# A change to a kernel

A Trainium2 kernel in Tile for eight cores. Each change is traced through the code before it is run; then its result is given, and at the end why.

## The inputs

From the reference program:

~~~python
kernel_name = 'mk_vit_tower_d1_tok_img1024_r4_361add'
~~~

The reference program's inputs, by name, type and shape, before any split over the cores:

~~~text
x: bfloat16 [16, 1, 1024, 256]
L0_tok_W1: bfloat16 [256, 128]
L0_tok_b1: bfloat16 [128]
L0_tok_W2: bfloat16 [128, 1]
L0_tok_b2: bfloat16 [1]
L0_attn_W_k: bfloat16 [256, 256]
L0_attn_W_v: bfloat16 [256, 256]
L0_attn_W_q: bfloat16 [256, 256]
L0_ffn_W1: bfloat16 [8, 1024, 256]
L0_ffn_b1: bfloat16 [8, 1024]
L0_ffn_W2: bfloat16 [8, 256, 1024]
L0_ffn_b2: bfloat16 [8, 256]
~~~

## The kernel

This version passes the check below.

~~~python
import concourse.bass as bass
import concourse.tile as tile
from concourse import mybir
from concourse.libnrt import PhysicalAddress, get_dma_mask_from_physical, logical_to_physical_core_id
from concourse.masks import make_identity
F32 = mybir.dt.float32
BF = mybir.dt.bfloat16
AF = mybir.ActivationFunctionType
OP = mybir.AluOpType
ET = mybir.EngineType
T = 16
D = 256
NH = 16
HW = 1024
def input_shard_spec():
    c = ("core_a", "core_b", "hbm")
    return {
        "x": (None, None, c, None),
        "L0_ffn_W1": (c, None, None),
        "L0_ffn_b1": (c, None),
        "L0_ffn_W2": (c, None, None),
        "L0_ffn_b2": (c, None),
    }
def kernel(tc, ins, outs):
    nc = tc.nc
    x = ins["x"]
    out = outs[0]
    PE, ACT, DVE, POOL = nc.tensor, nc.scalar, nc.vector, nc.gpsimd
    BATCHES = [(0, 3), (3, 6), (6, 9), (9, 11), (11, 12), (12, 13), (13, 14), (14, 15), (15, 16)]
    GROUPS = [(0, 2), (2, 4), (4, 6), (6, 8), (8, 10), (10, 12), (12, 14), (14, 15), (15, 16)]
    from contextlib import ExitStack
    with ExitStack() as es:
        es.enter_context(nc.allow_low_precision(reason="bf16 state and activations"))
        cp = es.enter_context(tc.sbuf_pool(name="const", bufs=1))
        sp = es.enter_context(tc.sbuf_pool(name="state", bufs=2))
        wp = es.enter_context(tc.sbuf_pool(name="work", bufs=2))
        xs = cp.tile([128, T, D], BF, name="xs")
        xv = x[:, 0, :, :].rearrange("t b d -> b t d")
        wn = cp.tile([128, 3, 2, D], BF, name="wn")
        w1 = cp.tile([128, 8, D], BF, name="w1")
        w2 = cp.tile([128, 2, 1024], BF, name="w2")
        b1 = cp.tile([128, 8], BF, name="b1")
        b2 = cp.tile([1, D], BF, name="b2")
        def ldx(eng, i):
            eng.dma_start(out=xs[:, 4 * i:4 * i + 4, :], in_=xv[:, 4 * i:4 * i + 4, :])
        def ldw(eng, i):
            nm = ("L0_attn_W_k", "L0_attn_W_q", "L0_attn_W_v")[i]
            eng.dma_start(out=wn[:, i], in_=ins[nm][:, :].rearrange("(c p) d -> p c d", p=128))
        ident = cp.tile([128, 128], BF, name="ident")
        nident = cp.tile([128, 128], BF, name="nident")
        eps = cp.tile([128, 1], F32, name="eps")
        sel = cp.tile([128, 128], BF, name="sel")
        mhalf = cp.tile([128, 4], F32, name="mhalf")
        scr = cp.tile([128, 1], F32, name="scr")
        wT = cp.tile([128, 2, 3 * D], BF, name="wT")
        xnT = cp.tile([128, 2, T * 128], BF, name="xnT")
        cdiag = cp.tile([128, 128], BF, name="cdiag")
        coff = cp.tile([128, 128], BF, name="coff")
        dg = cp.tile([128, T, 128], BF, name="dg")
        sd = cp.tile([128, T], F32, name="sd")
        wr = cp.tile([128, 2, 3 * D], BF, name="wr")
        qs = cp.tile([128, T, D], BF, name="qs")
        kn = cp.tile([128, T, D], BF, name="kn")
        mg = cp.tile([128, 3 * D], BF, name="mg")
        mall = cp.tile([128, 8, 3 * D], BF, name="mall")
        ybuf = cp.tile([128, T, D], BF, name="ybuf")
        xT = ybuf[:].rearrange("p t d -> p (t d)").rearrange("p (k b) -> p k b", k=2)
        recv = cp.tile([128, 7, T, D], BF, name="recv")
        hbuf = cp.tile([128, T, D], BF, name="hbuf")
        st = cp.tile([128, T, 6], F32, name="st")
        mv = cp.tile([128, T, 2], F32, name="mv")
        rs = cp.tile([128, T], F32, name="rs")
        ks = cp.tile([128, T, 32], F32, name="ks")
        st2 = cp.tile([128, T, 6], F32, name="st2")
        mv2 = cp.tile([128, T, 2], F32, name="mv2")
        ve2 = cp.tile([128, T], F32, name="ve2")
        rs2 = cp.tile([128, T], F32, name="rs2")
        nb2 = cp.tile([128, T], F32, name="nb2")
        w2T = cp.tile([128, 8, D], BF, name="w2T")
        kb = cp.tile([128, T, D], BF, name="kb")
        kr = cp.tile([128, T, 32], BF, name="kr")
        clo = cp.tile([1, D], BF, name="clo")
        groups = [list(range(8))]
        es.enter_context(tc.manual_schedule(engines={ET.PE, ET.Activation, ET.DVE, ET.Pool}))
        for i in range(2):
            nc.sync.dma_start(out=xs[:, 2 * i:2 * i + 2, :], in_=xv[:, 2 * i:2 * i + 2, :])
        ldw(nc.scalar, 0)
        ldx(nc.scalar, 1)
        ldx(nc.sync, 2)
        ldw(nc.sync, 2)
        ldx(nc.sync, 3)
        ldw(nc.sync, 1)
        nc.sync.dma_start(out=w2[:], in_=ins["L0_ffn_W2"][0].rearrange("(c p) o -> p c o", p=128))
        nc.sync.dma_start(out=w1[:], in_=ins["L0_ffn_W1"][0].rearrange("(c p) d -> p c d", p=128))
        nc.sync.dma_start(out=b1[:], in_=ins["L0_ffn_b1"][0].rearrange("(c p) -> p c", p=128))
        nc.sync.dma_start(out=b2[:], in_=ins["L0_ffn_b2"][:, :])
        DVE.memset(eps[:], 1e-5)
        ACT.activation(scr[:], eps[:], AF.Sqrt)
        make_identity(nc, ident[:])
        DVE.tensor_scalar(nident[:], ident[:], -1.0, None, OP.mult)
        POOL.memset(coff[:], -1.0 / D)
        DVE.tensor_tensor(cdiag[:], ident[:], coff[:], OP.add)
        POOL.memset(sel[:], 0.0)
        POOL.memset(sel[0:2, :], 1.0)
        POOL.memset(mhalf[:], -0.5)
        POOL.memset(mg[:, 2 * D:], 0.0)
        def recipk(b):
            kf = ks[:, 4 * b:4 * b + 4, :].rearrange("p t n -> p (t n)")
            DVE.scalar_tensor_tensor(ks[:, 4 * b:4 * b + 4, :], sd[:, 4 * b:4 * b + 4].unsqueeze(2).broadcast_to([128, 4, 32]), 1e-6, ks[:, 4 * b:4 * b + 4, :], OP.mult, OP.add)
            DVE.reciprocal(kr[:, 4 * b:4 * b + 4, :].rearrange("p t n -> p (t n)"), kf)
        def knmul(b):
            DVE.tensor_tensor(
                kn[:, 4 * b:4 * b + 4, :].rearrange("p t (c j n) -> p (t c) j n", c=2, j=8),
                kb[:, 4 * b:4 * b + 4, :].rearrange("p t (c j n) -> p (t c) j n", c=2, j=8),
                kr[:, 4 * b:4 * b + 4, :].rearrange("p t (c n) -> p (t c) n", c=2).unsqueeze(2).broadcast_to([128, 8, 8, NH]),
                OP.mult)
        def diag(t, eng):
            if eng is POOL:
                POOL.tensor_tensor(dg[:, t, :], ident[:], rs[:, t:t + 1].broadcast_to([128, 128]), OP.mult)
            else:
                DVE.tensor_scalar(dg[:, t, :], ident[:], rs[:, t:t + 1], None, OP.mult)
        def strans(u, pt):
            for i in range(2):
                t = 2 * u + i
                for kc in range(2):
                    PE.matmul(pt[:, i, kc, :], xs[:, t, kc * 128:(kc + 1) * 128], dg[:, t, :], start=(i == 0 and kc == 0), stop=True, skip_group_check=True)
        def scopy(u, pt, eng):
            o_ = xnT[:, :, 2 * u * 128:(2 * u + 2) * 128].rearrange("p k (i b) -> p i k b", i=2)
            (ACT.copy if eng is ACT else DVE.tensor_copy)(o_, pt)
        with tc.psum_pool(name="ps0", bufs=2) as p0:
            POOLSQ = (0, 1, 3, 4)
            ACTSQ = (2, 5, 7)
            pks = {}
            sqs = {}
            wps = {}
            def wtr(m):
                wps[m] = p0.tile([128, 2, 2, 128], BF, name="pt", bufs=3)
                for kc in range(2):
                    for c in range(2):
                        PE.transpose(wps[m][:, kc, c, :], wn[:, m, c, kc * 128:(kc + 1) * 128], ident[:])
            def wcp(m, kc, eng):
                o_ = wr[:, kc, m * D:(m + 1) * D].rearrange("p (c j n) -> p c j n", c=2, j=8)
                i_ = wps[m][:, kc].rearrange("p c (n j) -> p c j n", j=8)
                (ACT.copy if eng is ACT else DVE.tensor_copy)(o_, i_)
            def wcen(m):
                p = p0.tile([128, 2, D], F32, name="pk", bufs=4)
                for kc in range(2):
                    for k2 in range(2):
                        PE.matmul(p[:, kc, :], (cdiag if k2 == kc else coff)[:], wr[:, k2, m * D:(m + 1) * D], start=k2 == 0, stop=k2 == 1)
                wps[m] = p
            def wfin(m):
                ACT.copy(wT[:, :, m * D:(m + 1) * D], wps[m][:])
            def m_trans0(u):
                p = p0.tile([128, 2, 2, 128], BF, name="pt", bufs=3)
                for c in range(2):
                    for hc in range(2):
                        PE.transpose(p[:, c, hc, :], w2[:, hc, (2 * u + c) * 128:(2 * u + c + 1) * 128], ident[:])
                wps[10 + u] = p
            def m_tcopy0(u):
                ACT.copy(w2T[:, 2 * u:2 * u + 2, :].rearrange("p c (h o) -> p c h o", h=2), wps[10 + u][:])
            def stats(u):
                for t in (2 * u, 2 * u + 1):
                    DVE.bn_stats(st[:, t, :], xs[:, t, :])
            def aggr(u):
                for t in (2 * u, 2 * u + 1):
                    DVE.bn_aggr(mv[:, t, :], st[:, t, :])
            def stdv(b):
                ACT.activation(sd[:, 4 * b:4 * b + 4], mv[:, 4 * b:4 * b + 4, 1], AF.Sqrt, bias=eps[:, 0:1])
            pts0 = {}
            def xtr(u):
                pts0[u] = p0.tile([128, 2, 2, 128], BF, name="pt", bufs=3)
                for i in range(2):
                    for kc in range(2):
                        PE.transpose(pts0[u][:, i, kc, :], xs[:, 2 * u + i, kc * 128:(kc + 1) * 128], ident[:])
            def xcp(u, eng):
                o_ = xT[:, :, 2 * u * 128:(2 * u + 2) * 128].rearrange("p k (i b) -> p i k b", i=2)
                (ACT.copy if eng is ACT else DVE.tensor_copy)(o_, pts0[u][:])
            def kproj(u):
                pk = p0.tile([128, 2, D], F32, name="pk", bufs=4)
                for i in range(2):
                    t = 2 * u + i
                    for kc in range(2):
                        PE.matmul(pk[:, i, :], xT[:, kc, t * 128:(t + 1) * 128], wT[:, kc, 0:D], start=kc == 0, stop=kc == 1)
                pks[u] = pk
            def kcopy(u):
                ACT.copy(kb[:, 2 * u:2 * u + 2, :], pks[u][:])
                sqs[u] = hbuf[:, 2 * u:2 * u + 2, :]
                kv = kb[:, 2 * u:2 * u + 2, :]
                if u in ACTSQ:
                    ACT.activation(sqs[u], pks[u][:], AF.Square)
                else:
                    if u in POOLSQ:
                        POOL.tensor_tensor(sqs[u], kv, kv, OP.mult)
            def dsq(u):
                kv = kb[:, 2 * u:2 * u + 2, :]
                DVE.tensor_tensor(sqs[u], kv, kv, OP.mult)
            kps = {}
            def kred(b):
                kp = p0.tile([128, 128], F32, name="kp", bufs=1)
                for i in range(2):
                    sv = sqs[2 * b + i].rearrange("p t (c j n) -> p j t c n", c=2, j=8)
                    for j in range(8):
                        PE.matmul(kp[:, i * 64:(i + 1) * 64].rearrange("p (t c n) -> p t c n", t=2, c=2), ident[:], sv[:, j], start=j == 0 and i == 0, stop=j == 7, skip_group_check=True)
                kps[b] = kp
            def ksqrt(b):
                ACT.activation(ks[:, 4 * b:4 * b + 4, :].rearrange("p t n -> p (t n)"), kps[b][:], AF.Sqrt)
            warm = p0.tile([128, 512], F32, name="kp", bufs=1)
            def fill(n):
                for i in range(n):
                    PE.matmul(warm[:, 0:128], ident[:], nident[:], start=True, stop=True, skip_group_check=True)
            fill(14)
            xtr(0)
            stats(0)
            xcp(0, DVE)
            wtr(0)
            wcp(0, 0, ACT)
            wcp(0, 1, DVE)
            xtr(1)
            fill(2)
            xcp(1, DVE)
            wcen(0)
            wfin(0)
            aggr(0)
            xtr(2)
            xcp(2, DVE)
            kproj(0)
            kcopy(0)
            stats(1)
            for u in range(1, 8):
                if u + 2 < 8:
                    xtr(u + 2)
                    xcp(u + 2, DVE)
                if u == 2:
                    aggr(1)
                if u == 3:
                    stdv(0)
                kproj(u)
                kcopy(u)
                if u <= 4:
                    stats(u + 1)
                if u == 5:
                    aggr(2)
                    aggr(3)
                    DVE.reciprocal(rs[:, 0:4], sd[:, 0:4])
                    diag(0, DVE)
                    diag(1, DVE)
                if u == 6:
                    stdv(1)
            wtr(2)
            wcp(2, 0, DVE)
            wcp(2, 1, DVE)
            kred(0)
            ksqrt(0)
            px = p0.tile([128, 2, D], F32, name="pk", bufs=4)[:].rearrange("p i (k b) -> p i k b", k=2)
            strans(0, px)
            kred(1)
            ksqrt(1)
            wcen(2)
            wfin(2)
            dsq(6)
            stats(6)
            recipk(0)
            stats(7)
            DVE.reciprocal(rs[:, 4:8], sd[:, 4:8])
            for u in (4, 5, 6, 7):
                aggr(u)
            scopy(0, px, DVE)
            wtr(1)
            kred(2)
            ksqrt(2)
            kred(3)
            ksqrt(3)
            stdv(2)
            stdv(3)
            knmul(0)
            m_trans0(0)
            m_trans0(1)
            for t in range(2, 8):
                diag(t, POOL)
            ACT.activation(scr[:], eps[:], AF.Silu)
            wcp(1, 0, ACT)
            wcp(1, 1, ACT)
            wcen(1)
            wfin(1)
            m_tcopy0(0)
            m_tcopy0(1)
            DVE.reciprocal(rs[:, 8:16], sd[:, 8:16])
            for t in range(8, 16):
                diag(t, POOL)
        p1 = es.enter_context(tc.psum_pool(name="p1", bufs=1))
        S = [None, None]
        Q = {}
        dps = {}
        def bj(ap):
            return ap.rearrange("p (j n) -> p j n", j=8).unsqueeze(2).broadcast_to([128, 8, 8, NH])
        def v4(ap):
            return ap.rearrange("p (j i n) -> p j i n", j=8, i=8)
        def vproj(t):
            for h in range(2):
                d = p1.tile([128, 128], F32, name=f"dps{h}")
                for kc in range(2):
                    PE.matmul(d[:], xnT[:, kc, t * 128:(t + 1) * 128], wT[:, kc, 2 * D + h * 128:2 * D + (h + 1) * 128], start=kc == 0, stop=(kc == 1 and t == 0), skip_group_check=True)
                dps[t, h] = d
        qp = {}
        def qproj(u):
            p = p1.tile([128, 2, D], F32, name="qp")
            for i in range(2):
                t = 2 * u + i
                for kc in range(2):
                    PE.matmul(p[:, i, :], xnT[:, kc, t * 128:(t + 1) * 128], wT[:, kc, D:2 * D], start=kc == 0, stop=kc == 1)
            qp[u] = p
        def qcopy(u):
            ACT.copy(qs[:, 2 * u:2 * u + 2, :], qp[u][:])
        sqp = {}
        sls = {}
        def qred(t, h):
            if h == 0:
                sqp[t] = p1.tile([128, D], F32, name="sqp")
            for j in range(8):
                PE.matmul(sqp[t][:, h * 128:(h + 1) * 128], ident[:], Q[t, h][:, j * 128:(j + 1) * 128], start=(h == 0 and j == 0), stop=j == 7, skip_group_check=True)
        def silu(t):
            sl = wp.tile([128, D], BF, name="sl")
            sc = wp.tile([128, D], BF, name="sc")
            src = sqp[t][:].rearrange("p (c i n) -> p c i n", c=2, i=8)
            ACT.activation(sl[:].rearrange("p (c n i) -> p c i n", c=2, i=8), src, AF.Silu)
            ACT.copy(sc[:].rearrange("p (c n i) -> p c i n", c=2, i=8), src)
            sls[t] = (sl, sc)
        os_ = {}
        def post_o(t):
            os_[t] = wp.tile([128, D], BF, name="o")
            DVE.tensor_tensor(os_[t][:], sls[t][0][:], sls[t][1][:], OP.mult)
        def post_h(t):
            DVE.tensor_tensor(hbuf[:, t, :], os_[t][:], xs[:, t, :], OP.add)
        def post_s(t):
            DVE.bn_stats(st2[:, t, :], hbuf[:, t, :])
        def post_a(t):
            DVE.bn_aggr(mv2[:, t, :], st2[:, t, :])
        def group_of(t):
            for (a, b) in GROUPS:
                if a <= t < b:
                    return a, b
        def post_v(t):
            a, b = group_of(t)
            if t == b - 1:
                DVE.tensor_scalar(ve2[:, a:b], mv2[:, a:b, 1], 1e-5, None, OP.add)
                power(a, b)
        def post_n(t):
            a, b = group_of(t)
            if t == a:
                DVE.scalar_tensor_tensor(nb2[:, a:b], mv2[:, a:b, 0], -1.0, rs2[:, a:b], OP.mult, OP.mult)
        def power(a, b):
            POOL.tensor_tensor(rs2[:, a:b], ve2[:, a:b], mhalf[:, 0:b - a], OP.pow)
        hns = {}
        pts = {}
        hTs = {}
        zs = {}
        def hnorm(t, eng):
            hn = wp.tile([128, D], BF, name="hn")
            if eng is DVE:
                DVE.tensor_scalar(hn[:], hbuf[:, t, :], mv2[:, t, 0:1], rs2[:, t:t + 1], OP.subtract, OP.mult)
            else:
                ACT.activation(hn[:], hbuf[:, t, :], AF.Identity, bias=nb2[:, t:t + 1], scale=rs2[:, t:t + 1])
            hns[t] = hn
        def htrans(t):
            pt = p1.tile([128, 512], F32, name="pt")[:].bitcast(BF).rearrange("p (a k b) -> p a k b", a=4, k=2)
            for kc in range(2):
                PE.transpose(pt[:, 0, kc, :], hns[t][:, kc * 128:(kc + 1) * 128], ident[:])
            pts[t] = pt
        def hcopy(t):
            hT = wp.tile([128, 2, 128], BF, name="hT")
            ACT.copy(hT[:], pts[t][:, 0])
            hTs[t] = hT
        def zmm(t):
            g = t // 2
            z = p1.tile([128, 512], F32, name="z")[:, 0:D]
            PE.matmul(z, ident[:], hbuf[:, t, :], start=True, stop=False)
            PE.matmul(z, sel[:], mall[:, g, 2 * D:], start=False, stop=False)
            for kc in range(2):
                PE.matmul(z, hTs[t][:, kc, :], mall[:, g, kc * D:(kc + 1) * D], start=False, stop=kc == 1)
            zs[t] = z
        def ycopy(t):
            ACT.copy(ybuf[:, t, :], zs[t])
        P = {}
        U = {}
        dd = {}
        A = {}
        def mulP(t, h):
            P[h] = wp.tile([128, HW], BF, name=f"P{h}", bufs=1)
            for c in range(2):
                r = slice(c * 512, (c + 1) * 512)
                k = kn[:, t, h * 128 + c * 64:h * 128 + (c + 1) * 64].rearrange("p (j n) -> p j n", j=4).unsqueeze(2).broadcast_to([128, 4, 8, NH])
                DVE.tensor_tensor(P[h][:, r].rearrange("p (j i n) -> p j i n", j=4, i=8), S[h][:, r].rearrange("p (j i n) -> p j i n", j=4, i=8), k, OP.mult)
        def red(t, h):
            for j in range(8):
                PE.matmul(dps[t, h][:], nident[:], P[h][:, j * 128:(j + 1) * 128], start=False, stop=j == 7, skip_group_check=True)
        def delta(t, h):
            dd[h] = wp.tile([128, 128], BF, name=f"d{h}")
            ACT.copy(dd[h][:], dps[t, h][:])
        def mulU(t, h):
            U[h] = wp.tile([128, HW], BF, name=f"U{h}")
            DVE.tensor_tensor(
                v4(U[h][:]), dd[h][:].rearrange("p (i n) -> p i n", i=8).unsqueeze(1).broadcast_to([128, 8, 8, NH]),
                bj(kn[:, t, h * 128:(h + 1) * 128]), OP.mult)
        def addS():
            for c in range(2):
                A[0, c] = p1.tile([128, 512], F32, name=f"A{c}")
                PE.matmul(A[0, c][:], ident[:], S[0][:, c * 512:(c + 1) * 512], start=True, stop=False)
        def addU():
            for c in range(2):
                PE.matmul(A[0, c][:], ident[:], U[0][:, c * 512:(c + 1) * 512], start=False, stop=True)
        def addV():
            A[1] = wp.tile([128, HW], BF, name="A1")
            DVE.tensor_tensor(A[1][:], S[1][:], U[1][:], OP.add)
        def tanh(t, h):
            Sn = sp.tile([128, HW], BF, name=f"S{h}", bufs=3)
            if t == 0:
                ACT.activation(Sn[:], U[h][:], AF.Tanh)
            elif h == 0:
                for c in range(2):
                    ACT.activation(Sn[:, c * 512:(c + 1) * 512], A[0, c][:], AF.Tanh)
            else:
                for c in range(2):
                    ACT.activation(Sn[:, c * 512:(c + 1) * 512], A[1][:, c * 512:(c + 1) * 512], AF.Tanh)
            S[h] = Ss[t, h] = Sn
        Ss = {}
        def mulQ(t, h, eng):
            Q[t, h] = wp.tile([128, HW], BF, name=f"Q{h}", bufs=3)
            eng.tensor_tensor(v4(Q[t, h][:]), v4(Ss[t, h][:]), bj(qs[:, t, h * 128:(h + 1) * 128]), OP.mult)
        mp = {}
        def m_trans(u):
            p = p1.tile([128, 512], BF, name="z")[:].rearrange("p (c h i) -> p c h i", c=2, h=2)
            for c in range(2):
                for hc in range(2):
                    PE.transpose(p[:, c, hc, :], w2[:, hc, (2 * u + c) * 128:(2 * u + c + 1) * 128], ident[:])
            mp[u] = p
        def m_tcopy(u):
            ACT.copy(w2T[:, 2 * u:2 * u + 2, :].rearrange("p c (h o) -> p c h o", h=2), mp[u])
        def m_mm(hc, half):
            if half == 0:
                mp["m"] = p1.tile([128, 512], F32, name="z")
            for c in range(4 * half, 4 * half + 4):
                PE.matmul(mp["m"][:, 0:D], w1[:, c, hc * 128:(hc + 1) * 128], w2T[:, c, :], start=c == 0, stop=c == 7)
        def m_copy(hc):
            ACT.copy(mg[:, hc * D:(hc + 1) * D], mp["m"][:, 0:D])
        def m_bias():
            mp["b"] = p1.tile([128, 512], F32, name="z")
            for c in range(8):
                PE.matmul(mp["b"][0:1, 0:D], b1[:, c:c + 1], w2T[:, c, :], start=c == 0, stop=False)
            PE.matmul(mp["b"][0:1, 0:D], ident[0:1, 0:1], b2[:], start=False, stop=True)
        def m_bhi():
            ACT.copy(mg[0:1, 2 * D:], mp["b"][0:1, 0:D])
        def m_blo():
            PE.matmul(mp["b"][0:1, 0:D], nident[0:1, 0:1], mg[0:1, 2 * D:], start=False, stop=True, skip_group_check=True)
        def m_blc():
            ACT.copy(clo[:], mp["b"][0:1, 0:D])
            nc.sync.dma_start(out=mg[1:2, 2 * D:], in_=clo[:])
        with tc.collective(replica_groups=groups, shared_outs=[mall[:], recv[:]], sems=1 + len(BATCHES)) as cc:
            def m_send():
                cc.remote_dma_broadcast_einops(mall[:], mg[:], remote_sem=cc.sems[0], repeat="R p f -> S p R f")
                cc.wait_inc(cc.sems[0], 16, acquire=[mall[:]])
            def send(bi):
                t0, t1 = BATCHES[bi]
                sem = cc.sems[1 + bi]
                for arm in tc.SwitchCoreId([ET.Pool, ET.SP], n=256):
                    rank = arm.logical % 8
                    node = arm.node_id_4
                    base = arm.logical - rank
                    phys = [logical_to_physical_core_id(base + r, node) for r in range(8)]
                    if rank != 0:
                        dst = PhysicalAddress.from_phys(phys[0])
                        cc.remote_dma(
                            recv[:, rank - 1, t0:t1, :], ybuf[:, t0:t1, :], remote_sem=sem,
                            pid=dst.pnc, routing_id=dst.rid,
                            dma_engine_mask=get_dma_mask_from_physical(phys[rank], phys[0]))
                    else:
                        inc = sum(bin(get_dma_mask_from_physical(phys[r], phys[0])).count("1") for r in range(1, 8))
                        cc.wait_inc(sem, inc, acquire=[recv[:, :, t0:t1, :]])
                        ov = out[t0:t1].rearrange("t b d -> b t d")
                        nc.sync.dma_start(out=ov[0:128], in_=ybuf[:, t0:t1, :])
                        for t in range(t0, t1):
                            nc.sync.dma_start(out=out[t, 128:].rearrange("(r p) d -> p r d", p=128), in_=recv[:, :, t, :])
            done = [0]
            QDVE = (9,)
            def do_y(u):
                ycopy(u)
                if u == BATCHES[done[0]][1] - 1:
                    send(done[0])
                    done[0] += 1
            def m_all(f, *a):
                return lambda: f(*a)
            pxs = {}
            def early_pe(t):
                pxs[t + 1] = p1.tile([128, 512], F32, name="pt")[:].rearrange("p (i k b) -> p i k b", i=2, k=2)
                strans(t + 1, pxs[t + 1])
                if t > 0:
                    qproj(t)
            EARLY_ACT = {
                0: [m_all(m_tcopy, 2)],
                1: [m_all(m_tcopy, 3)],
                2: [m_all(m_copy, 0)],
                3: [m_all(m_copy, 1)],
                4: [m_all(m_bhi), m_all(m_blo), m_all(m_blc)],
            }
            EARLY_PE = {
                0: [m_all(m_trans, 2)],
                1: [m_all(m_trans, 3)],
                2: [m_all(m_mm, 0, 0), m_all(m_mm, 0, 1)],
                3: [m_all(m_mm, 1, 0), m_all(m_mm, 1, 1)],
                4: [m_all(m_bias)],
            }
            vproj(0)
            qproj(0)
            for t in range(T):
                last = t == T - 1
                hn_t, hc_t, y_t = t - 5, t - 6, t - 6
                if t > 0:
                    mulP(t, 0)
                    red(t, 0)
                if t >= 3:
                    post_a(t - 3)
                if hn_t >= 0:
                    post_n(hn_t)
                if hc_t >= 0:
                    htrans(hc_t)
                if t > 0:
                    mulP(t, 1)
                    red(t, 1)
                    addS()
                if t >= 3:
                    post_v(t - 3)
                if t >= 2:
                    silu(t - 2)
                delta(t, 0)
                if hc_t >= 0:
                    hcopy(hc_t)
                if hn_t >= 0:
                    hnorm(hn_t, ACT)
                delta(t, 1)
                if t == 0:
                    qcopy(0)
                if y_t >= 1:
                    do_y(y_t - 1)
                if t >= 2:
                    post_o(t - 2)
                mulU(t, 0)
                if t >= 2:
                    post_h(t - 2)
                mulU(t, 1)
                if t <= 6:
                    early_pe(t)
                if t == 7:
                    qproj(7)
                if t > 0:
                    addU()
                for f in EARLY_PE.get(t, ()):
                    f()
                if t > 0:
                    addV()
                if t - 1 in QDVE:
                    mulQ(t - 1, 1, DVE)
                if t >= 2:
                    post_s(t - 2)
                if t in (0, 2, 4):
                    recipk(t // 2 + 1)
                if t in (1, 3, 5):
                    knmul(t // 2 + 1)
                tanh(t, 0)
                tanh(t, 1)
                if t <= 6:
                    scopy(t + 1, pxs[t + 1], ACT)
                if 1 <= t <= 7:
                    qcopy(t)
                for f in EARLY_ACT.get(t, ()):
                    f()
                mulQ(t, 0, DVE if last else POOL)
                if t not in QDVE:
                    mulQ(t, 1, DVE if last else POOL)
                if hc_t >= 0:
                    zmm(hc_t)
                if t + 1 < T:
                    vproj(t + 1)
                if t == 5:
                    m_send()
                if t >= 1:
                    qred(t - 1, 0)
                    qred(t - 1, 1)
            htrans(10)
            post_a(13)
            post_v(13)
            hnorm(11, DVE)
            silu(14)
            do_y(9)
            hcopy(10)
            zmm(10)
            htrans(11)
            post_o(14)
            post_h(14)
            qred(15, 0)
            qred(15, 1)
            post_s(14)
            do_y(10)
            hcopy(11)
            zmm(11)
            post_a(14)
            silu(15)
            post_v(14)
            hnorm(12, DVE)
            htrans(12)
            post_o(15)
            post_h(15)
            hnorm(13, DVE)
            post_s(15)
            hcopy(12)
            do_y(11)
            post_a(15)
            zmm(12)
            post_v(15)
            htrans(13)
            hnorm(14, DVE)
            hcopy(13)
            do_y(12)
            zmm(13)
            htrans(14)
            hnorm(15, DVE)
            hcopy(14)
            do_y(13)
            zmm(14)
            htrans(15)
            hcopy(15)
            do_y(14)
            zmm(15)
            do_y(15)
~~~

## The check

Each version is built for the chip and then run in the instruction-level simulator with its race detector on. The run must end, and the outputs must be finite and agree with the reference within bounds. A version can fail by a data race, a semaphore race, a deadlock, NaN or inf, wrong values, a read of memory that it has not written, or a refusal by the build. The simulator fills memory that was never written with NaN and refuses most reads of bytes that still belong to an earlier tile. Tile gives a tile its slot at its first write; tiles of one tag take their slots in the order in which the code first writes them, while other ready work may be reordered; a deadlock over slots is found when the kernel is built.

## Change 1, to the kernel above

~~~diff
--- before.py
+++ after.py
@@ -86,10 +86,10 @@
             nc.sync.dma_start(out=xs[:, 2 * i:2 * i + 2, :], in_=xv[:, 2 * i:2 * i + 2, :])
         ldw(nc.scalar, 0)
         ldx(nc.scalar, 1)
+        ldw(nc.sync, 2)
+        ldw(nc.sync, 1)
         ldx(nc.sync, 2)
-        ldw(nc.sync, 2)
         ldx(nc.sync, 3)
-        ldw(nc.sync, 1)
         nc.sync.dma_start(out=w2[:], in_=ins["L0_ffn_W2"][0].rearrange("(c p) o -> p c o", p=128))
         nc.sync.dma_start(out=w1[:], in_=ins["L0_ffn_W1"][0].rearrange("(c p) d -> p c d", p=128))
         nc.sync.dma_start(out=b1[:], in_=ins["L0_ffn_b1"][0].rearrange("(c p) -> p c", p=128))
@@ -127,14 +127,24 @@
         def scopy(u, pt, eng):
             o_ = xnT[:, :, 2 * u * 128:(2 * u + 2) * 128].rearrange("p k (i b) -> p i k b", i=2)
             (ACT.copy if eng is ACT else DVE.tensor_copy)(o_, pt)
-        with tc.psum_pool(name="ps0", bufs=2) as p0:
+        p1 = es.enter_context(tc.psum_pool(name="p1", bufs=1))
+        def bank(name):
+            return p1.tile([128, 512], F32, name=name)
+        rot = {"a": 0, "b": 0}
+        ROT = {"a": ("A0", "A1", "z"), "b": ("sqp", "qp", "pt", "dps0")}
+        def rbank(r):
+            rot[r] += 1
+            return bank(ROT[r][(rot[r] - 1) % len(ROT[r])])
+        def bfv(t):
+            return t[:].bitcast(BF)
+        if True:
             POOLSQ = (0, 1, 3, 4)
             ACTSQ = (2, 5, 7)
             pks = {}
             sqs = {}
             wps = {}
             def wtr(m):
-                wps[m] = p0.tile([128, 2, 2, 128], BF, name="pt", bufs=3)
+                wps[m] = bfv(rbank("a"))[:, 0:512].rearrange("p (a c b) -> p a c b", a=2, c=2)
                 for kc in range(2):
                     for c in range(2):
                         PE.transpose(wps[m][:, kc, c, :], wn[:, m, c, kc * 128:(kc + 1) * 128], ident[:])
@@ -143,21 +153,23 @@
                 i_ = wps[m][:, kc].rearrange("p c (n j) -> p c j n", j=8)
                 (ACT.copy if eng is ACT else DVE.tensor_copy)(o_, i_)
             def wcen(m):
-                p = p0.tile([128, 2, D], F32, name="pk", bufs=4)
+                p = rbank("b")[:].rearrange("p (a c) -> p a c", a=2)
                 for kc in range(2):
                     for k2 in range(2):
                         PE.matmul(p[:, kc, :], (cdiag if k2 == kc else coff)[:], wr[:, k2, m * D:(m + 1) * D], start=k2 == 0, stop=k2 == 1)
                 wps[m] = p
             def wfin(m):
-                ACT.copy(wT[:, :, m * D:(m + 1) * D], wps[m][:])
-            def m_trans0(u):
-                p = p0.tile([128, 2, 2, 128], BF, name="pt", bufs=3)
-                for c in range(2):
-                    for hc in range(2):
-                        PE.transpose(p[:, c, hc, :], w2[:, hc, (2 * u + c) * 128:(2 * u + c + 1) * 128], ident[:])
+                ACT.copy(wT[:, :, m * D:(m + 1) * D], wps[m])
+            def m_trans0(nm, u):
+                p = bfv(bank(nm)).rearrange("p (u c h i) -> p u c h i", u=2, c=2, h=2)
+                for v in range(2):
+                    for c in range(2):
+                        for hc in range(2):
+                            PE.transpose(p[:, v, c, hc, :], w2[:, hc, (2 * (u + v) + c) * 128:(2 * (u + v) + c + 1) * 128], ident[:])
                 wps[10 + u] = p
-            def m_tcopy0(u):
-                ACT.copy(w2T[:, 2 * u:2 * u + 2, :].rearrange("p c (h o) -> p c h o", h=2), wps[10 + u][:])
+            def m_tcopy(u):
+                v = u % 2
+                ACT.copy(w2T[:, 2 * u:2 * u + 2, :].rearrange("p c (h o) -> p c h o", h=2), wps[10 + u - v][:, v])
             def stats(u):
                 for t in (2 * u, 2 * u + 1):
                     DVE.bn_stats(st[:, t, :], xs[:, t, :])
@@ -168,26 +180,26 @@
                 ACT.activation(sd[:, 4 * b:4 * b + 4], mv[:, 4 * b:4 * b + 4, 1], AF.Sqrt, bias=eps[:, 0:1])
             pts0 = {}
             def xtr(u):
-                pts0[u] = p0.tile([128, 2, 2, 128], BF, name="pt", bufs=3)
+                pts0[u] = bfv(rbank("a"))[:, 0:512].rearrange("p (a c b) -> p a c b", a=2, c=2)
                 for i in range(2):
                     for kc in range(2):
                         PE.transpose(pts0[u][:, i, kc, :], xs[:, 2 * u + i, kc * 128:(kc + 1) * 128], ident[:])
             def xcp(u, eng):
                 o_ = xT[:, :, 2 * u * 128:(2 * u + 2) * 128].rearrange("p k (i b) -> p i k b", i=2)
-                (ACT.copy if eng is ACT else DVE.tensor_copy)(o_, pts0[u][:])
+                (ACT.copy if eng is ACT else DVE.tensor_copy)(o_, pts0[u])
             def kproj(u):
-                pk = p0.tile([128, 2, D], F32, name="pk", bufs=4)
+                pk = rbank("b")[:].rearrange("p (a c) -> p a c", a=2)
                 for i in range(2):
                     t = 2 * u + i
                     for kc in range(2):
                         PE.matmul(pk[:, i, :], xT[:, kc, t * 128:(t + 1) * 128], wT[:, kc, 0:D], start=kc == 0, stop=kc == 1)
                 pks[u] = pk
             def kcopy(u):
-                ACT.copy(kb[:, 2 * u:2 * u + 2, :], pks[u][:])
+                ACT.copy(kb[:, 2 * u:2 * u + 2, :], pks[u])
                 sqs[u] = hbuf[:, 2 * u:2 * u + 2, :]
                 kv = kb[:, 2 * u:2 * u + 2, :]
                 if u in ACTSQ:
-                    ACT.activation(sqs[u], pks[u][:], AF.Square)
+                    ACT.activation(sqs[u], pks[u], AF.Square)
                 else:
                     if u in POOLSQ:
                         POOL.tensor_tensor(sqs[u], kv, kv, OP.mult)
@@ -196,15 +208,19 @@
                 DVE.tensor_tensor(sqs[u], kv, kv, OP.mult)
             kps = {}
             def kred(b):
-                kp = p0.tile([128, 128], F32, name="kp", bufs=1)
+                kp = rbank("a")[:, 0:128]
                 for i in range(2):
                     sv = sqs[2 * b + i].rearrange("p t (c j n) -> p j t c n", c=2, j=8)
                     for j in range(8):
                         PE.matmul(kp[:, i * 64:(i + 1) * 64].rearrange("p (t c n) -> p t c n", t=2, c=2), ident[:], sv[:, j], start=j == 0 and i == 0, stop=j == 7, skip_group_check=True)
                 kps[b] = kp
             def ksqrt(b):
-                ACT.activation(ks[:, 4 * b:4 * b + 4, :].rearrange("p t n -> p (t n)"), kps[b][:], AF.Sqrt)
-            warm = p0.tile([128, 512], F32, name="kp", bufs=1)
+                ACT.activation(ks[:, 4 * b:4 * b + 4, :].rearrange("p t n -> p (t n)"), kps[b], AF.Sqrt)
+            warm = bank("dps1")
+            def fill2(n):
+                w = bank("A0")
+                for i in range(n):
+                    PE.matmul(w[:, 0:128], ident[:], nident[:], start=True, stop=True, skip_group_check=True)
             def fill(n):
                 for i in range(n):
                     PE.matmul(warm[:, 0:128], ident[:], nident[:], start=True, stop=True, skip_group_check=True)
@@ -223,6 +239,9 @@
             aggr(0)
             xtr(2)
             xcp(2, DVE)
+            wtr(2)
+            wcp(2, 0, ACT)
+            wcp(2, 1, ACT)
             kproj(0)
             kcopy(0)
             stats(1)
@@ -231,63 +250,51 @@
                     xtr(u + 2)
                     xcp(u + 2, DVE)
                 if u == 2:
+                    wtr(1)
                     aggr(1)
                 if u == 3:
+                    wcen(2)
+                    wcp(1, 0, ACT)
+                    wcp(1, 1, ACT)
                     stdv(0)
                 kproj(u)
                 kcopy(u)
-                if u <= 4:
-                    stats(u + 1)
+                if u == 3:
+                    wfin(2)
                 if u == 5:
+                    wcen(1)
+                    wfin(1)
+                    kred(0)
                     aggr(2)
                     aggr(3)
                     DVE.reciprocal(rs[:, 0:4], sd[:, 0:4])
                     diag(0, DVE)
                     diag(1, DVE)
+                if u <= 4:
+                    stats(u + 1)
                 if u == 6:
                     stdv(1)
-            wtr(2)
-            wcp(2, 0, DVE)
-            wcp(2, 1, DVE)
-            kred(0)
-            ksqrt(0)
-            px = p0.tile([128, 2, D], F32, name="pk", bufs=4)[:].rearrange("p i (k b) -> p i k b", k=2)
-            strans(0, px)
+                    ksqrt(0)
+            strans0 = rbank("b")[:].rearrange("p (i k b) -> p i k b", i=2, k=2)
+            strans(0, strans0)
             kred(1)
+            recipk(0)
+            scopy(0, strans0, DVE)
             ksqrt(1)
-            wcen(2)
-            wfin(2)
-            dsq(6)
-            stats(6)
-            recipk(0)
-            stats(7)
             DVE.reciprocal(rs[:, 4:8], sd[:, 4:8])
-            for u in (4, 5, 6, 7):
-                aggr(u)
-            scopy(0, px, DVE)
-            wtr(1)
+            aggr(4)
+            aggr(5)
+            knmul(0)
             kred(2)
             ksqrt(2)
+            stdv(2)
+            for t in range(2, 8):
+                diag(t, POOL)
             kred(3)
             ksqrt(3)
-            stdv(2)
-            stdv(3)
-            knmul(0)
-            m_trans0(0)
-            m_trans0(1)
-            for t in range(2, 8):
+            DVE.reciprocal(rs[:, 8:12], sd[:, 8:12])
+            for t in range(8, 12):
                 diag(t, POOL)
-            ACT.activation(scr[:], eps[:], AF.Silu)
-            wcp(1, 0, ACT)
-            wcp(1, 1, ACT)
-            wcen(1)
-            wfin(1)
-            m_tcopy0(0)
-            m_tcopy0(1)
-            DVE.reciprocal(rs[:, 8:16], sd[:, 8:16])
-            for t in range(8, 16):
-                diag(t, POOL)
-        p1 = es.enter_context(tc.psum_pool(name="p1", bufs=1))
         S = [None, None]
         Q = {}
         dps = {}
@@ -297,31 +304,31 @@
             return ap.rearrange("p (j i n) -> p j i n", j=8, i=8)
         def vproj(t):
             for h in range(2):
-                d = p1.tile([128, 128], F32, name=f"dps{h}")
+                d = bank(f"dps{h}")[:, 0:128]
                 for kc in range(2):
-                    PE.matmul(d[:], xnT[:, kc, t * 128:(t + 1) * 128], wT[:, kc, 2 * D + h * 128:2 * D + (h + 1) * 128], start=kc == 0, stop=(kc == 1 and t == 0), skip_group_check=True)
+                    PE.matmul(d, xnT[:, kc, t * 128:(t + 1) * 128], wT[:, kc, 2 * D + h * 128:2 * D + (h + 1) * 128], start=kc == 0, stop=(kc == 1 and t == 0), skip_group_check=True)
                 dps[t, h] = d
         qp = {}
         def qproj(u):
-            p = p1.tile([128, 2, D], F32, name="qp")
+            p = bank("qp")[:].rearrange("p (a c) -> p a c", a=2)
             for i in range(2):
                 t = 2 * u + i
                 for kc in range(2):
                     PE.matmul(p[:, i, :], xnT[:, kc, t * 128:(t + 1) * 128], wT[:, kc, D:2 * D], start=kc == 0, stop=kc == 1)
             qp[u] = p
         def qcopy(u):
-            ACT.copy(qs[:, 2 * u:2 * u + 2, :], qp[u][:])
+            ACT.copy(qs[:, 2 * u:2 * u + 2, :], qp[u])
         sqp = {}
         sls = {}
         def qred(t, h):
             if h == 0:
-                sqp[t] = p1.tile([128, D], F32, name="sqp")
+                sqp[t] = bank("sqp")[:, 0:D]
             for j in range(8):
                 PE.matmul(sqp[t][:, h * 128:(h + 1) * 128], ident[:], Q[t, h][:, j * 128:(j + 1) * 128], start=(h == 0 and j == 0), stop=j == 7, skip_group_check=True)
         def silu(t):
             sl = wp.tile([128, D], BF, name="sl")
             sc = wp.tile([128, D], BF, name="sc")
-            src = sqp[t][:].rearrange("p (c i n) -> p c i n", c=2, i=8)
+            src = sqp[t].rearrange("p (c i n) -> p c i n", c=2, i=8)
             ACT.activation(sl[:].rearrange("p (c n i) -> p c i n", c=2, i=8), src, AF.Silu)
             ACT.copy(sc[:].rearrange("p (c n i) -> p c i n", c=2, i=8), src)
             sls[t] = (sl, sc)
@@ -350,6 +357,8 @@
                 DVE.scalar_tensor_tensor(nb2[:, a:b], mv2[:, a:b, 0], -1.0, rs2[:, a:b], OP.mult, OP.mult)
         def power(a, b):
             POOL.tensor_tensor(rs2[:, a:b], ve2[:, a:b], mhalf[:, 0:b - a], OP.pow)
+        def power4():
+            POOL.tensor_tensor(rs[:, 12:16], sd[:, 12:16], mhalf[:], OP.pow)
         hns = {}
         pts = {}
         hTs = {}
@@ -362,7 +371,7 @@
                 ACT.activation(hn[:], hbuf[:, t, :], AF.Identity, bias=nb2[:, t:t + 1], scale=rs2[:, t:t + 1])
             hns[t] = hn
         def htrans(t):
-            pt = p1.tile([128, 512], F32, name="pt")[:].bitcast(BF).rearrange("p (a k b) -> p a k b", a=4, k=2)
+            pt = bfv(bank("pt")).rearrange("p (a k b) -> p a k b", a=4, k=2)
             for kc in range(2):
                 PE.transpose(pt[:, 0, kc, :], hns[t][:, kc * 128:(kc + 1) * 128], ident[:])
             pts[t] = pt
@@ -372,7 +381,7 @@
             hTs[t] = hT
         def zmm(t):
             g = t // 2
-            z = p1.tile([128, 512], F32, name="z")[:, 0:D]
+            z = bank("z")[:, 0:D]
             PE.matmul(z, ident[:], hbuf[:, t, :], start=True, stop=False)
             PE.matmul(z, sel[:], mall[:, g, 2 * D:], start=False, stop=False)
             for kc in range(2):
@@ -392,10 +401,10 @@
                 DVE.tensor_tensor(P[h][:, r].rearrange("p (j i n) -> p j i n", j=4, i=8), S[h][:, r].rearrange("p (j i n) -> p j i n", j=4, i=8), k, OP.mult)
         def red(t, h):
             for j in range(8):
-                PE.matmul(dps[t, h][:], nident[:], P[h][:, j * 128:(j + 1) * 128], start=False, stop=j == 7, skip_group_check=True)
+                PE.matmul(dps[t, h], nident[:], P[h][:, j * 128:(j + 1) * 128], start=False, stop=j == 7, skip_group_check=True)
         def delta(t, h):
             dd[h] = wp.tile([128, 128], BF, name=f"d{h}")
-            ACT.copy(dd[h][:], dps[t, h][:])
+            ACT.copy(dd[h][:], dps[t, h])
         def mulU(t, h):
             U[h] = wp.tile([128, HW], BF, name=f"U{h}")
             DVE.tensor_tensor(
@@ -403,7 +412,7 @@
                 bj(kn[:, t, h * 128:(h + 1) * 128]), OP.mult)
         def addS():
             for c in range(2):
-                A[0, c] = p1.tile([128, 512], F32, name=f"A{c}")
+                A[0, c] = bank(f"A{c}")
                 PE.matmul(A[0, c][:], ident[:], S[0][:, c * 512:(c + 1) * 512], start=True, stop=False)
         def addU():
             for c in range(2):
@@ -427,32 +436,23 @@
             Q[t, h] = wp.tile([128, HW], BF, name=f"Q{h}", bufs=3)
             eng.tensor_tensor(v4(Q[t, h][:]), v4(Ss[t, h][:]), bj(qs[:, t, h * 128:(h + 1) * 128]), OP.mult)
         mp = {}
-        def m_trans(u):
-            p = p1.tile([128, 512], BF, name="z")[:].rearrange("p (c h i) -> p c h i", c=2, h=2)
-            for c in range(2):
-                for hc in range(2):
-                    PE.transpose(p[:, c, hc, :], w2[:, hc, (2 * u + c) * 128:(2 * u + c + 1) * 128], ident[:])
-            mp[u] = p
-        def m_tcopy(u):
-            ACT.copy(w2T[:, 2 * u:2 * u + 2, :].rearrange("p c (h o) -> p c h o", h=2), mp[u])
-        def m_mm(hc, half):
-            if half == 0:
-                mp["m"] = p1.tile([128, 512], F32, name="z")
-            for c in range(4 * half, 4 * half + 4):
-                PE.matmul(mp["m"][:, 0:D], w1[:, c, hc * 128:(hc + 1) * 128], w2T[:, c, :], start=c == 0, stop=c == 7)
+        def m_mm(hc):
+            mp[hc] = bank("z")
+            for c in range(8):
+                PE.matmul(mp[hc][:, 0:D], w1[:, c, hc * 128:(hc + 1) * 128], w2T[:, c, :], start=c == 0, stop=c == 7)
         def m_copy(hc):
-            ACT.copy(mg[:, hc * D:(hc + 1) * D], mp["m"][:, 0:D])
+            ACT.copy(mg[:, hc * D:(hc + 1) * D], mp[hc][:, 0:D])
         def m_bias():
-            mp["b"] = p1.tile([128, 512], F32, name="z")
+            mp["b"] = mp[0][0:1, D:]
             for c in range(8):
-                PE.matmul(mp["b"][0:1, 0:D], b1[:, c:c + 1], w2T[:, c, :], start=c == 0, stop=False)
-            PE.matmul(mp["b"][0:1, 0:D], ident[0:1, 0:1], b2[:], start=False, stop=True)
+                PE.matmul(mp["b"], b1[:, c:c + 1], w2T[:, c, :], start=c == 0, stop=False)
+            PE.matmul(mp["b"], ident[0:1, 0:1], b2[:], start=False, stop=True)
         def m_bhi():
-            ACT.copy(mg[0:1, 2 * D:], mp["b"][0:1, 0:D])
+            ACT.copy(mg[0:1, 2 * D:], mp["b"])
         def m_blo():
-            PE.matmul(mp["b"][0:1, 0:D], nident[0:1, 0:1], mg[0:1, 2 * D:], start=False, stop=True, skip_group_check=True)
+            PE.matmul(mp["b"], nident[0:1, 0:1], mg[0:1, 2 * D:], start=False, stop=True, skip_group_check=True)
         def m_blc():
-            ACT.copy(clo[:], mp["b"][0:1, 0:D])
+            ACT.copy(clo[:], mp["b"])
             nc.sync.dma_start(out=mg[1:2, 2 * D:], in_=clo[:])
         with tc.collective(replica_groups=groups, shared_outs=[mall[:], recv[:]], sems=1 + len(BATCHES)) as cc:
             def m_send():
@@ -490,26 +490,25 @@
                 return lambda: f(*a)
             pxs = {}
             def early_pe(t):
-                pxs[t + 1] = p1.tile([128, 512], F32, name="pt")[:].rearrange("p (i k b) -> p i k b", i=2, k=2)
+                pxs[t + 1] = bank("pt")[:].rearrange("p (i k b) -> p i k b", i=2, k=2)
                 strans(t + 1, pxs[t + 1])
                 if t > 0:
                     qproj(t)
             EARLY_ACT = {
-                0: [m_all(m_tcopy, 2)],
-                1: [m_all(m_tcopy, 3)],
-                2: [m_all(m_copy, 0)],
+                0: [m_all(m_tcopy, 2), m_all(m_tcopy, 3)],
+                1: [m_all(m_tcopy, 0), m_all(m_tcopy, 1)],
+                2: [m_all(m_copy, 0), m_all(m_bhi), m_all(m_blo), m_all(m_blc)],
                 3: [m_all(m_copy, 1)],
-                4: [m_all(m_bhi), m_all(m_blo), m_all(m_blc)],
             }
             EARLY_PE = {
-                0: [m_all(m_trans, 2)],
-                1: [m_all(m_trans, 3)],
-                2: [m_all(m_mm, 0, 0), m_all(m_mm, 0, 1)],
-                3: [m_all(m_mm, 1, 0), m_all(m_mm, 1, 1)],
-                4: [m_all(m_bias)],
+                2: [m_all(m_mm, 0), m_all(m_bias)],
+                3: [m_all(m_mm, 1)],
             }
             vproj(0)
             qproj(0)
+            m_trans0("sqp", 2)
+            m_trans0("z", 0)
+            fill2(20)
             for t in range(T):
                 last = t == T - 1
                 hn_t, hc_t, y_t = t - 5, t - 6, t - 6
@@ -538,6 +537,7 @@
                 delta(t, 1)
                 if t == 0:
                     qcopy(0)
+                    ACT.activation(scr[:], eps[:], AF.Silu)
                 if y_t >= 1:
                     do_y(y_t - 1)
                 if t >= 2:
@@ -560,10 +560,19 @@
                     mulQ(t - 1, 1, DVE)
                 if t >= 2:
                     post_s(t - 2)
-                if t in (0, 2, 4):
-                    recipk(t // 2 + 1)
+                if t == 0:
+                    stats(6)
+                if t == 2:
+                    stats(7)
+                    aggr(6)
+                    aggr(7)
+                    DVE.tensor_scalar(sd[:, 12:16], mv[:, 12:16, 1], 1e-5, None, OP.add)
+                if t == 5:
+                    DVE.tensor_tensor(sd[:, 12:16], sd[:, 12:16], rs[:, 12:16], OP.mult)
                 if t in (1, 3, 5):
-                    knmul(t // 2 + 1)
+                    recipk((t + 1) // 2)
+                if t in (2, 4, 6):
+                    knmul(t // 2)
                 tanh(t, 0)
                 tanh(t, 1)
                 if t <= 6:
@@ -572,6 +581,11 @@
                     qcopy(t)
                 for f in EARLY_ACT.get(t, ()):
                     f()
+                if t == 4:
+                    m_send()
+                    power4()
+                    for t_ in range(12, 16):
+                        diag(t_, POOL)
                 mulQ(t, 0, DVE if last else POOL)
                 if t not in QDVE:
                     mulQ(t, 1, DVE if last else POOL)
@@ -579,8 +593,6 @@
                     zmm(hc_t)
                 if t + 1 < T:
                     vproj(t + 1)
-                if t == 5:
-                    m_send()
                 if t >= 1:
                     qred(t - 1, 0)
                     qred(t - 1, 1)
~~~

### Trace

1. The diff, hunk by hunk.
 - Loads: `ldw(nc.sync, 2)` and `ldw(nc.sync, 1)` move ahead of `ldx(nc.sync, 2)`; buffers `wn`, `xs`.
 - Pool: `ps0` goes. `p1` opens early, with `bank(name)` and two rotations: a = A0, A1, z; b = sqp, qp, pt, dps0.
 - Helpers: `wtr`, `wcen`, `xtr`, `kproj`, `kred` use `rbank`. `m_trans0(nm, u)` fills one bank with two u's; `m_tcopy` picks by `u % 2`. `warm` is dps1; `fill2` uses A0.
 - Prologue: W_v and W_q work moves into the u loop. The block after the loop is rewritten, and `dsq(6)`, `stats(6)`, `stats(7)`, `aggr(6)`, `aggr(7)`, `stdv(3)`, `m_trans0(0/1)` and the last reciprocal and diags leave it.
 - `power4` is added; `vproj`, `qproj`, `qred`, `htrans`, `zmm`, `addS` get whole-bank tiles.
 - `m_mm` takes one argument; `m_bias` writes `mp[0][0:1, D:]`.
 - Main loop: MLP tables shift earlier, stats for t 12..15 go to t=0 and t=2, `recipk` goes to odd t, `knmul` to even t, `m_send` to t=4.

2. PSUM space. The names are A0, A1, z, sqp, qp, pt, dps0, dps1, each [128, 512] F32 = 2 KiB with bufs=1. That is 8 banks of 8, so it fits with nothing spare.

3. Rotation a: does any new tile take a bank whose old tile is still read later in the trace?
 xtr0 A0, wtr0 A1, xtr1 z, xtr2 A0, wtr2 A1; then xtr3 z, xtr4 A0, wtr1 A1, xtr5 z, xtr6 A0, xtr7 A1, kred0 z, kred1 A0, kred2 A1, kred3 z.
 The tight spots: xtr7 takes A1 at u=5, and `wcp(1, 0, ACT)`, `wcp(1, 1, ACT)` read wtr1's tile at u=3. kred3 takes z after `ksqrt(0)` at u=6. `fill2` takes A0 after `ksqrt(1)`. Each last read is traced before the next first write, so no slot cycle appears.

4. Rotation b: wcen0 sqp, kproj0 qp, kproj1 pt, kproj2 dps0, wcen2 sqp, kproj3 qp, kproj4 pt, kproj5 dps0, wcen1 sqp, kproj6 qp, kproj7 pt, strans0 dps0.
 wcen1 at u=5 needs wfin(2), traced at u=3. strans0 needs kcopy(5). vproj(0) then needs dps0 from `scopy(0, strans0, DVE)`, traced earlier. Both hold.

5. Does the MLP transpose read the right half? `m_trans0("sqp", 2)` stores `wps[12]`, `m_trans0("z", 0)` stores `wps[10]`. `m_tcopy(3)` gives v=1 and index 10+3-1=12; `m_tcopy(1)` gives index 10. The view is 2*2*2*128 = 1024 bf16, one bank. The sqp tile is read at t=0, before qred(0) at t=1; the z tile is read at t=1, before m_mm(0) at t=2. The indices agree.

6. `m_bias` shares bank z with m_mm(0). Its `start=c == 0` clears has_written bits over the bank on the first quadrant. The Trainium skill's PSUM page states that bits are cleared and data kept. The m_mm(0) group has ended (`stop=c == 7`), so its columns 0..255 stay right. `m_blo` adds to columns whose bits were set by the bias group itself. Its operand row is written by `m_bhi`, traced just before.

7. Late statistics. stats(6) at t=0, stats(7) with aggr(6), aggr(7) at t=2, then `sd[:, 12:16]` = var + 1e-5. At t=4 `power4` gives rs = that to -0.5; at t=5 sd*rs is the square root, and `recipk(3)` follows in the same trip. dg 12 and 13 are written at t=4, and strans(6) reads them in early_pe(5). knmul(3) is at t=6, and kn[12] is first used at t=12. knmul(1) at t=2 precedes its use at t=4. All sources precede their reads.

8. `m_send` at t=4: mg columns come from m_copy(0) at t=2, m_copy(1) at t=3, and the bias rows at t=2. mall is first read by zmm(0) at t=6. Nothing is missing.

9. The removed `dsq(6)`: who writes `sqs[6]` now? In `kcopy`, `sqs[u] = hbuf[:, 2 * u:2 * u + 2, :]` only names a view. The writes are `if u in ACTSQ` with (2, 5, 7) and `if u in POOLSQ` with (0, 1, 3, 4). Both tuples are unchanged context lines.
 Run: u=0 Pool, 1 Pool, 2 ACT, 3 Pool, 4 Pool, 5 ACT, 6 neither, 7 ACT. For u=6, `kcopy` writes only kb[:, 12:14].
 In the old code the only other writer was the removed `dsq(6)`. The new loop body and the block after it, printed entire, contain no `dsq` call; the definition remains uncalled.

10. Could something else write hbuf[:, 12:14] first? The remaining writer is `post_h(t)`, at `hbuf[:, t, :]`, reached for t=12 in trip 14. `kred(3)` stands before `vproj(0)`, and for i=0 reads `sqs[2 * b + i]` = sqs[6] as the moving operand: `PE.matmul(kp[...], ident[:], sv[:, j], ...)`, for all 8 j. hbuf is a bufs=1 const tile already placed by the writes for u=0, so the view has an address, but bytes 12:14 hold nothing yet.

11. Consequence: the matmul reads never-written SBUF on every schedule. That memory is NaN, and kp columns 0..63 depend on it, then `ksqrt(3)` and `ks[:, 12:16]`, then recipk(3) and knmul(3), and the state from t=12.

12. Weighing. Bank rotations and the moved statistics close. The certain fault is the lost square for u=6, met in the prologue at kred(3), before any output. It is a read of memory never written. The forecast is a failure of that kind.

Verdict before the run: it reads memory that it has not written, or goes out of bounds (chance of passing: 3 in 100).

### Result

The version read memory that it had not written, or went out of bounds.

~~~text
concourse.bass_interp.WorkerFailure: Worker process crashed during simulation: 1 (exit code 1), 2 (exit code 1), 3 (exit code 1), 4 (exit code 1), 5 (exit code 1), 6 (exit code 1), 7 (exit code 1), 8 (exit code 1)
Worker 1 raised RuntimeError: Attempt to read data for sbuf tensor hbuf_128 (id: 31) accessed memory that's uninitialized
(The other workers' errors are in this exception's `raised`, and on stderr.)
~~~

## Trying a fix

Step 9 of the trace found this fault. The message's uninitialized `hbuf_128` is `hbuf`, viewed by `sqs[6]` and read in `kred(3)`. A repair must restore the square for u=6 ahead of that read. `dsq(6)` on DVE leaves `ACTSQ` and `POOLSQ` as they are.

~~~diff
--- before.py
+++ after.py
@@ -281,4 +281,5 @@
             recipk(0)
             scopy(0, strans0, DVE)
+            dsq(6)
             ksqrt(1)
             DVE.reciprocal(rs[:, 4:8], sd[:, 4:8])
~~~

`dsq(6)` reads `kb[:, 12:14]`, written by `kcopy(6)`, and fills `hbuf[:, 12:14]` before `kred(3)`. DVE then waits only for work traced earlier, so no cycle forms. No buffer or PSUM bank is added. The other squares are all written. The remaining risk is a fault that the early stop hid, in the rotated banks, the shared z bank or the late statistics; a recount of them finds none. Chance of passing: 90 in 100.

The patched version passed the check.

The pass confirms that `dsq(6)` before `kred(3)` cures the fault; the patched version was not run on a chip. Besides the write before its read, it makes DVE wait for `kcopy(6)`; `recipk(0)`, traced before it, already waits for `ksqrt(0)`, which follows `kcopy(6)` on ACT. It takes back one part of the change, the removal of that DVE multiply, and puts the multiply at a new place. Adding 6 to `POOLSQ` is another place to mend, untested here.

## Why change 1 failed

The deciding rule is the stated check: memory must be written before it is read. Before the change, the explicit call `dsq(6)` in the block after the u loop protected `kred(3)`, because both tuples already left 6 out. By the code, a chip (not run) would also be harmed: whatever bytes lay there would enter `ks[:, 12:14]` and hence `kn` for t=12 and 13.

The trace in hindsight. The forecast was right, and by the true cause. Steps 9 and 10 decided it.

Step 1 is loose in two places. `wtr(2)` and the two `wcp(2, ...)` calls move ahead of the u loop, not into it, as the order in step 3 has it. The last reciprocal and diags do not wholly leave the block after the loop: `rs[:, 8:12]` and the diags for t=8 to 11 stay there, and only t=12 to 15 move. Neither slip touches the verdict.

Step 11 is right to name kp columns 0..63: for i=0 these columns hold t=12 and 13. What overreaches is "then `ks[:, 12:16]`": 64 columns fill `ks[:, 12:14]` only, since each t has 32.

The run stopped at the read, so the bank rotations of steps 3 and 4, the shared bank of step 6 and the late statistics of step 7 were first run to the end in the patched version, which leaves them unchanged and passed.

To carry over. When a change removes a call that fills a buffer for one index of a set split among engines by membership tuples, run every index through the tuples and confirm that each still has a writer before the shared reader.
